# A change to a kernel

A Trainium2 kernel in raw Bass for eight cores. Each change is traced through the code before it is run; then its result is given, and at the end why.

## The kernel

This version passes the check below. Parts that the changes do not touch are left out, as marked.

~~~python
from contextlib import ExitStack
import numpy as np
import ml_dtypes
import concourse.bass as bass
import concourse.mybir as mybir
from concourse.bass_utils import run_bass_kernel_spmd
F32 = mybir.dt.float32
BF16 = mybir.dt.bfloat16
AX = mybir.AxisListType.X
AF = mybir.ActivationFunctionType
ALU = mybir.AluOpType
NT = 64
NQ = 32
KR = 4
NS = KR * NQ
LAST = (KR - 1) * NQ
EPS = 1e-5
ISQ = 1.0 / 32.0
NXN = 12
FOLD_AT = {2: 1, 3: 3, 4: 3, 5: 3, 6: 3, 7: 3}
def folds_before(g):
    return sum(n for k, n in FOLD_AT.items() if k < g)
def chunk_piece(q):
    a, b = q * 10 // 16, (q + 1) * 10 // 16
    return a if b > a and a < 16 else None
class Arena:
    def __init__(self, nc, at):
        self.nc, self.at = nc, at
    def new(self, name, shape, dt):
        size = int(np.prod(shape[1:])) * (2 if dt == BF16 else 4)
        t = self.nc.alloc_sbuf_tensor_at(name, shape, dt, offset=self.at)
        self.at += (size + 31) // 32 * 32
        return t
def landed(e, sems, i):
    n = len(sems)
    e.wait_ge(sems[i % n], 16 * (i // n + 1))
def out_rows(h):
    return np.concatenate([np.arange(128 * i + 64 * h, 128 * i + 64 * h + 64) for i in range(NT)])
def build():
    nc = bass.Bass("TRN2", target_bir_lowering=False)
    def dram_in(n, s, dt=F32):
        return nc.dram_tensor(n, s, dt, kind="ExternalInput").ap()
    def scratch(n, s, dt=F32):
        return nc.dram_tensor(n, s, dt, kind="Internal").ap()
    x_d = dram_in("x", [8192, 1024])
    wp0_d, wdT_d, wcN_d, wcT_d, wrT_d, wT_d, wq_d, wk_d, wvT_d = (
        dram_in(n, [1024, 1024]) for n in ("wp0", "wdT", "wcN", "wcT", "wrT", "wT", "wq", "wk", "wvT"))
# ... lines 48 to 58 left out
    out_d = nc.dram_tensor("out", [4096, 1024], F32, kind="ExternalOutput").ap()
# ... lines 60 to 63 left out
    ident, ones_f = cf[:, 0:128], cf[:, 145:273]
    bqT, bkT, Dcol = cf[:, 128:136], cf[:, 136:144], cf[:, 144:145]
    sel2 = cf[0:2, 273:275]
    L_b, ones_b = cb[:, 0:128], cb[:, 131:259]
# ... lines 68 to 76 left out
    mv2 = [base.new(f"mv2_{p}", [128, 6], F32) for p in range(2)]
    mv3 = [base.new(f"mv3_{p}", [128, 6], F32) for p in range(2)]
    mv4 = [base.new(f"mv4_{p}", [128, 4], F32) for p in range(2)]
    bqh = base.new("bqh", [128, 8, 2], BF16)
# ... lines 81 to 89 left out
    alp = base.new("alp", [128, 4], F32)
    W_eff = base.new("W_eff", [128, 8, 1024], BF16)
    bf_bc = base.new("bf_bc", [128, 1024], F32)
    zone1 = base.at
    z1 = Arena(nc, zone1)
    W_dd = z1.new("W_dd", [128, 8, 1024], BF16)
    WrT = z1.new("WrT", [128, 8, 1024], BF16)
    xr = [z1.new(f"xr{p}", [128, 1024], F32) for p in range(6)]
    A1_bc = z1.new("A1_bc", [128, 1024], F32)
    bd_bc = z1.new("bd_bc", [128, 1024], F32)
    zone2 = z1.at
    z2 = Arena(nc, zone2)
    R2 = z2.new("R2", [128, 1024], F32)
    BC = z2.new("BC", [128, 1024], F32)
    pass_at = z2.at
    p1 = Arena(nc, pass_at)
    Wp0 = p1.new("Wp0", [128, 8, 1024], BF16)
    WdT = p1.new("WdT", [128, 8, 1024], BF16)
    stage_at = p1.at
    stg = [p1.new(f"stg{p}", [128, 1024], F32) for p in range(2)]
    prod = nc.alloc_sbuf_tensor_at("prod", [128, 3712], F32, offset=stage_at)
    p1.at = stage_at + 3712 * 4
    xn_at = p1.at
    xn1 = [p1.new(f"xn1_{p}", [128, 1024], BF16) for p in range(NXN)]
    diag = nc.alloc_sbuf_tensor_at("diag", [128, 8, 128], F32, offset=xn_at)
    junk1 = nc.alloc_sbuf_tensor_at("junk1", [128, 512], F32, offset=xn_at + 6 * 2048)
    s_hi = nc.alloc_sbuf_tensor_at("s_hi", [128, 8, 128], BF16, offset=xn_at + 4 * 2048)
    s_lo = nc.alloc_sbuf_tensor_at("s_lo", [128, 8, 128], BF16, offset=xn_at + 5 * 2048)
    racc = p1.new("racc", [128, 3, 512], F32)
    wc_at = p1.at
    WcN = p1.new("WcN", [128, 8, 1024], BF16)
    WcT = p1.new("WcT", [128, 8, 1024], BF16)
    lo = Arena(nc, wc_at + 16384)
    ldT = lo.new("ldT_sb", [100, 4], BF16)
    luT = lo.new("luT_sb", [4, 50], BF16)
    da_sb = lo.new("da_sb", [100, 1024], BF16)
    uaT = lo.new("uaT_sb", [50, 1024], BF16)
    t1 = lo.new("t1", [4, 1024], BF16)
    t2 = lo.new("t2", [50, 1024], BF16)
    over1 = p1.at
    p2 = Arena(nc, pass_at)
    xnb = p2.new("xnb", [128, 1024], BF16)
    xnT = [p2.new(f"xnT{p}", [128, 8, 128], BF16) for p in range(5)]
    D_ = [p2.new(f"dl{p}", [128, 1024], F32) for p in range(2)]
    p2_at, p2.at = p2.at, stage_at
    E_ = [p2.new(f"ea{p}", [128, 1024], F32) for p in range(2)]
# ... lines 136 to 151 left out
    M = nc.alloc_sbuf_tensor_at("M", [128, 8, 1024], BF16, offset=zone1)
# ... lines 153 to 158 left out
    KT = [ch[p].new(f"KT{p}", [128, 8, 2048], BF16) for p in range(2)]
    V = [ch[p].new(f"V{p}", [128, 16, 1024], BF16) for p in range(2)]
# ... lines 161 to 164 left out
    P = [at.new(f"P{p}", [128, 2048], BF16) for p in range(2)]
    PT = [at.new(f"PT{p}", [128, 16, 128], BF16) for p in range(2)]
# ... lines 167 to 183 left out
    END = max(at.at, over1, p2c.at)
    assert END <= 229368, (END, at.at, over1, p2c.at)
    def banks(*named):
        with ExitStack() as st:
            return [st.enter_context(nc.psum_tensor(n, [128, 512 * k], F32)) for n, k in named]
    G0, G1, G2, Srow, G3, G4, G5, rot = banks(("G0", 1), ("G1", 1), ("G2", 1), ("Srow", 1), ("G3", 1),
                                              ("G4", 1), ("G5", 1), ("rot", 1))
    PF, BCp, PZ, PY = banks(("PF", 2), ("BCp", 2), ("PZ", 2), ("PY", 2))
    PU, PCs, LoA, LoB = banks(("PU", 2), ("PCs", 2), ("LoA", 2), ("LoB", 2))
    Pc2, Pc, Ps0, Mq0, Mq1, Mq2, Mq3 = banks(("Pc2", 2), ("Pc", 1), ("Ps0", 1), ("Mq0", 1), ("Mq1", 1),
                                             ("Mq2", 1), ("Mq3", 1))
    Mq = [Mq0, Mq1, Mq2, Mq3]
    PS, PV, EP = banks(("PS", 4), ("PV", 2), ("EP", 2))
    S = nc.alloc_semaphore
    def ring(n, k):
        return [S(f"{n}{p}") for p in range(k)]
    cb_ld, cf_ld, row_ld, eps_v = S("cb_ld"), S("cf_ld"), S("row_ld"), S("eps_v")
    lora_ld, wfold_ld, wc_ld = S("lora_ld"), S("wfold_ld"), S("wc_ld")
    stg_ld = ring("stg_ld", 2)
    stg_p = S("stg_p")
    wqk_ld, wv_ld, bv_ld = S("wqk_ld"), S("wv_ld"), S("bv_ld")
    lora_mm, lora_cp = S("lora_mm"), S("lora_cp")
    x_ld = ring("x_ld", 6)
    bs1_v, mv1_v, r1_s, nm1_v, xn1_s = S("bs1_v"), S("mv1_v"), S("r1_s"), S("nm1_v"), S("xn1_s")
    g02_mm, g35_mm = S("g02_mm"), S("g35_mm")
    ra_mm, rb_mm, rc_mm, ra_v, rb_v, rc_v = (S(n) for n in ("ra_mm", "rb_mm", "rc_mm", "ra_v", "rb_v", "rc_v"))
    f_mm, f_cp, r1a_s = S("f_mm"), S("f_cp"), S("r1a_s")
    srow_cp, scol_mm, scol_v, shl_v = S("srow_cp"), S("scol_mm"), S("scol_v"), S("shl_v")
    row_v, prod_v, rsum_v, diag_v = S("row_v"), S("prod_v"), S("rsum_v"), S("diag_v")
    cs_mm, uc_mm, bc_v, r2_v = S("cs_mm"), S("uc_mm"), S("bc_v"), S("r2_v")
    xnb_s, z_mm, zb_v, e_s, dl_s = S("xnb_s"), S("z_mm"), S("zb_v"), S("e_s"), S("dl_s")
    xnT_ld = ring("xnT_ld", 1)
    da_p, ea_s, t_p, g_v, u1_v, u_p = S("da_p"), S("ea_s"), S("t_p"), S("g_v"), S("u1_v"), S("u_p")
    y_mm, c_mm, cs_v, x1_v, x1b_p = S("y_mm"), S("c_mm"), S("cs_v"), S("x1_v"), S("x1b_p")
    bs2_v, mv2_v, r2a_s, r2b_s, n2_s, xn2_s = (S(n) for n in ("bs2_v", "mv2_v", "r2a_s", "r2b_s", "n2_s", "xn2_s"))
    m3_v, e3_v, q3_s, r3a_s, r3b_s, n3_s, xn3_s = (S(n) for n in ("m3_v", "e3_v", "q3_s", "r3a_s", "r3b_s", "n3_s", "xn3_s"))
    xn2T_ld = ring("xn2T_ld", 1)
    ff_mm, x2_v = S("ff_mm"), S("x2_v")
    x2_st = ring("x2_st", 2)
    xn3_st = ring("xn3_st", 2)
    m_mm, m_cp, bq_v, bk_v, dot_v = S("m_mm"), S("m_cp"), S("bq_v"), S("bk_v"), S("dot_v")
    c_done, c2_done, s0_mm, ccol_v, c2_v, s0_v = (S(n) for n in ("c_done", "c2_done", "s0_mm", "ccol_v", "c2_v", "s0_v"))
    xqT_ld = ring("xqT_ld", 2)
    xg_ld = ring("xg_ld", 2)
    q_mm, q_cp, kq_v, kap_v = S("q_mm"), S("q_cp"), S("kq_v"), S("kap_v")
    q_st = ring("q_st", 2)
    KT_ld, V_ld = ring("KT_ld", 2), ring("V_ld", 2)
    qT_ld = ring("qT_ld", 3)
    s_mm, mx_v, mm_v, nbk_v, nb_v, al_s, ex_s, l_v = (S(n) for n in (
        "s_mm", "mx_v", "mm_v", "nbk_v", "nb_v", "al_s", "ex_s", "l_v"))
    rl_v, alp_v = S("rl_v"), S("alp_v")
    PT_ld = ring("PT_ld", 2)
    pv_mm, z_v = S("pv_mm"), S("z_v")
    z_st, zl_ld = ring("z_st", 2), ring("zl_ld", 2)
    zp_p, znT_ld = S("zp_p"), ring("znT_ld", 2)
    wv_mm, x2l_ld, x2b_p, x3_v = S("wv_mm"), ring("x2l_ld", 2), S("x2b_p"), S("x3_v")
    bs4_v, mv4_v, r4a_s, r4b_s, nm4_v, xn4_s = (S(n) for n in ("bs4_v", "mv4_v", "r4a_s", "r4b_s", "nm4_v", "xn4_s"))
    xn4T_ld = ring("xn4T_ld", 2)
    x3f_p, f2_mm, ot_v = S("x3f_p"), S("f2_mm"), S("ot_v")
    o_st = ring("o_st", 2)
    def product(t, out, lhs, rhs, sem):
        for h in range(2):
            for k in range(8):
                ins = t.matmul(out[:, h * 512:(h + 1) * 512], lhs(k), rhs(k, h), start=(k == 0), stop=(k == 7))
        ins.then_inc(sem, 1)
    def halves(w):
        return lambda k, h: w[:, k, h * 512:(h + 1) * 512]
    def tensor_lora(t):
        t.wait_ge(lora_ld, 64)
        for h in range(2):
            ins = t.matmul(LoA[0:4, h * 512:(h + 1) * 512], ldT[:, :], da_sb[:, h * 512:(h + 1) * 512],
                           start=True, stop=True)
        ins.then_inc(lora_mm, 1)
        t.wait_ge(lora_cp, 1)
        for h in range(2):
            ins = t.matmul(LoB[0:50, h * 512:(h + 1) * 512], luT[:, :], t1[:, h * 512:(h + 1) * 512],
                           start=True, stop=True)
        ins.then_inc(lora_mm, 1)
        t.wait_ge(lora_cp, 2)
    def tensor_lora_block(t, m):
        lo_ps = (LoA, LoB)[m % 2]
        if m >= 2:
            t.wait_ge(lora_cp, 2 + m - 1)
        for h in range(2):
            ins = t.matmul(lo_ps[:, h * 512:(h + 1) * 512], t2[:, m * 128:(m + 1) * 128],
                           uaT[:, h * 512:(h + 1) * 512], start=True, stop=True)
        ins.then_inc(lora_mm, 1)
    def tensor_pass1(t):
        t.wait_ge(cb_ld, 16)
        tensor_lora(t)
        fold = 0
        def block(ps, c0, n, i, row, col, first, last):
            xn = xn1[i % NXN]
            return t.matmul(ps[:, c0:c0 + n], xn[:, row * 128:(row + 1) * 128], xn[:, col * 128:col * 128 + n],
                            start=first, stop=last)
        def rows_0_1(i):
            t.wait_ge(xn1_s, i + 1)
            xn = xn1[i % NXN]
            block(G0, 0, 512, i, 0, 0, i == 0, i == NT - 1)
            block(G1, 0, 512, i, 0, 4, i == 0, i == NT - 1)
            block(G2, 0, 512, i, 1, 1, i == 0, i == NT - 1)
            t.matmul(Srow[0:2, :], half0, xn[:, 0:512], start=(i == 0), stop=False)
            return t.matmul(Srow[0:2, :], half1, xn[:, 512:1024], start=False, stop=(i == NT - 1))
        def rows_2_4(i):
            block(G3, 0, 512, i, 2, 2, i == 0, i == NT - 1)
            block(G4, 0, 512, i, 3, 3, i == 0, i == NT - 1)
            return block(G5, 0, 512, i, 4, 4, i == 0, i == NT - 1)
        def rotating(g, parts, sem):
            for row, col, c0, n in parts:
                for i in range(8 * g, 8 * g + 8):
                    ins = block(rot, c0, n, i, row, col, i == 8 * g, i == 8 * g + 7)
            ins.then_inc(sem, 1)
        def fold_half(u):
            m, h = u // 2, u % 2
            if u == 0:
                t.wait_ge(wfold_ld, 64)
            for k in range(8):
                ins = t.matmul(rot[:, :], Wp0[:, k, m * 128:(m + 1) * 128], WdT[:, k, h * 512:(h + 1) * 512],
                               start=(k == 0), stop=(k == 7))
            ins.then_inc(f_mm, 1)
        for g in range(8):
            nf = FOLD_AT.get(g, 0)
            for i in range(8 * g, 8 * g + 4):
                rows_0_1(i)
                if g == 0:
                    tensor_lora_block(t, 2 * i)
                    tensor_lora_block(t, 2 * i + 1)
            if nf == 3:
                t.wait_ge(rc_v, g)
                fold_half(fold)
                fold += 1
            for i in range(8 * g + 4, 8 * g + 8):
                ins = rows_0_1(i)
            if g == 7:
                ins.then_inc(g02_mm, 1)
            if g == 0:
                t.wait_ge(lora_cp, 10)
            else:
                t.wait_ge(rc_v, g)
                if fold > 0:
                    t.wait_ge(f_cp, fold)
            rotating(g, ((1, 5, 0, 384), (3, 7, 384, 128)), ra_mm)
            rows_2_4(8 * g)
            rows_2_4(8 * g + 1)
            t.wait_ge(ra_v, g + 1)
            if nf == 3:
# ... lines 330 to 351 left out
    def column_sum(t):
        t.wait_ge(srow_cp, 1)
        t.wait_ge(cf_ld, 16)
        for j in range(4):
            ins = t.matmul(Srow[:, 2 * j:2 * j + 2], s_row[:, j * 128:(j + 1) * 128], sel2, start=True, stop=True)
        ins.then_inc(scol_mm, 1)
    def tensor_sums(t):
        t.wait_ge(shl_v, 2)
        t.wait_ge(row_v, 1)
        t.wait_ge(prod_v, 3)
        for h in range(2):
            for j, s_ in enumerate((s_hi, s_lo)):
                for k in range(8):
                    ins = t.matmul(PCs[:, h * 512:(h + 1) * 512], s_[:, k, :], WcT[:, k, h * 512:(h + 1) * 512],
                                   start=(j == 0 and k == 0), stop=(j == 1 and k == 7))
        ins.then_inc(cs_mm, 1)
    PRODS = []
# ... lines 369 to 374 left out
    def tensor_uc(t):
        started = [False, False]
        t.wait_ge(row_v, 3)
        for j, (at_, first, n) in enumerate(PRODS):
            t.wait_ge(prod_v, j + 1)
            while n > 0:
# ... lines 381 to 389 left out
    def tensor_delta(t, i):
        landed(t, xnT_ld, i)
        if i == 0:
            t.wait_ge(prod_v, 5)
            t.wait_ge(row_v, 5)
            t.wait_ge(f_cp, 16)
        elif i == 1:
            t.wait_ge(zb_v, 1)
        else:
            t.wait_ge(cs_v, i - 1)
        product(t, PZ, lambda k: xnT[i % 5][:, k, :], halves(W_dd), z_mm)
    def tensor_total(t, i):
        t.wait_ge(g_v, i + 1)
        t.wait_ge(zb_v, min(i + 2, NT))
        for h in range(2):
            ins = t.matmul(PZ[:, h * 512:(h + 1) * 512], ones_b, g_[i % 2][:, h * 512:(h + 1) * 512],
                           start=True, stop=True)
        ins.then_inc(c_mm, 1)
    def tensor_y(t, i):
        if i == 0:
            t.wait_ge(stg_p, 8)
            t.wait_ge(rc_v, 8)
            t.wait_ge(prod_v, 6)
            t.wait_ge(row_v, 6)
        else:
            t.wait_ge(x1_v, i)
        for h in range(2):
            for k in range(8):
                t.matmul(PY[:, h * 512:(h + 1) * 512], xnT[i % 5][:, k, :], WrT[:, k, h * 512:(h + 1) * 512],
                         start=(k == 0), stop=False)
        t.wait_ge(g_v, i + 1)
        for h in range(2):
            ins = t.matmul(PY[:, h * 512:(h + 1) * 512], L_b, g_[i % 2][:, h * 512:(h + 1) * 512],
                           start=False, stop=True)
        ins.then_inc(y_mm, 1)
    def tensor_ffn(t, i):
        landed(t, xn2T_ld, i)
        if i == 0:
            t.wait_ge(stg_p, 16)
            t.wait_ge(r2_v, 1)
        else:
            t.wait_ge(x2_v, i)
        product(t, PF, lambda k: xn2T[i % 2][:, k, :], halves(W_eff), ff_mm)
    def tensor_fold_qk(t, u):
        m, h = u // 2, u % 2
        if u == 0:
            t.wait_ge(wqk_ld, 256)
        if u < 2:
            t.wait_ge(cs_v, NT - 1)
        elif u < 8:
            t.wait_ge(m_cp, u - 1)
        elif u in (10, 11):
            t.wait_ge(x1_v, NT)
        elif u < 10:
            t.wait_ge(m_cp, u - 1)
        else:
            t.wait_ge(m_cp, u - 3)
        ps = Mq[u % 2] if u < 8 else Mq[u % 4]
        for k in range(8):
            ins = t.matmul(ps[:, :], Wq[:, k, m * 128:(m + 1) * 128], Wk[:, k, h * 512:(h + 1) * 512],
                           start=(k == 0), stop=(k == 7))
        ins.then_inc(m_mm, 1)
    def tensor_pass2(t):
        for n in range(-4, NT):
# ... lines 454 to 459 left out
            if n + 4 < NT:
                tensor_delta(t, n + 4)
            else:
                tensor_fold_qk(t, 2 * (n + 4 - NT))
                tensor_fold_qk(t, 2 * (n + 4 - NT) + 1)
            if n >= 0:
                tensor_ffn(t, n)
    def tensor_queries(t):
        for u in range(8, 16):
            tensor_fold_qk(t, u)
        t.wait_ge(bq_v, 2)
        t.wait_ge(u1_v, NT)
        for e in range(8):
            for k in range(8):
# ... lines 474 to 492 left out
    def tensor_attention(t):
# ... lines 494 to 521 left out
        def project(q):
            landed(t, znT_ld, q)
            if q == 0:
                t.wait_ge(wv_ld, 128)
            if q >= 2:
                t.wait_ge(ot_v, q - 1)
                t.wait_ge(x3_v, q)
            elif q == 1:
                t.wait_ge(x3_v, 1)
            product(t, EP, lambda k: znT[q % 2][:, k, :], halves(WvT), wv_mm)
        def ffn(q):
            landed(t, xn4T_ld, q)
            t.wait_ge(x3_v, min(q + 2, NQ))
            if q > 0:
                t.wait_ge(ot_v, q)
            product(t, EP, lambda k: xn4T[q % 2][:, k, :], halves(W_eff), f2_mm)
        for n in range(-2, NS + 3):
            if n + 2 < NS:
# ... lines 540 to 544 left out
            if LAST <= n - 1 < NS:
                project(n - 1 - LAST)
    def stats(v, src, st, bs_v, done, out, out_v):
        v.bn_stats(st[:, 0:6], src[:, 0:512]).then_inc(bs_v, 1)
        v.bn_stats(st[:, 6:12], src[:, 512:1024]).then_inc(bs_v, 1)
        v.wait_ge(bs_v, done)
        v.bn_aggr(out, st[:, :]).then_inc(out_v, 1)
    def vector_pass1(v):
        v.memset(s_eps[:, :], EPS).then_inc(eps_v, 1)
        v.memset(rp[:, :, :], 0.0).then_inc(eps_v, 1)
        def add_rot(g, j, mm, sem):
            v.wait_ge(mm, g + 1)
            if g == 0:
                v.tensor_copy(racc[:, j, :], rot[:, :]).then_inc(sem, 1)
            else:
                v.wait_ge(sem, g)
                v.tensor_add(racc[:, j, :], racc[:, j, :], rot[:, :]).then_inc(sem, 1)
        for b in range(NT // 2):
            for i in (2 * b, 2 * b + 1):
                landed(v, x_ld, i)
                stats(v, xr[i % 6], bst[i % 4], bs1_v, 2 * i + 2, mv1[:, i, :], mv1_v)
            if b >= 4 and b % 4 == 0:
                add_rot(b // 4 - 1, 0, ra_mm, ra_v)
            if b >= 5 and b % 4 == 1:
                add_rot(b // 4 - 1, 1, rb_mm, rb_v)
            if b >= 6 and b % 4 == 2:
                add_rot(b // 4 - 1, 2, rc_mm, rc_v)
            v.wait_ge(r1_s, 2 * b + 2)
            v.scalar_tensor_tensor(nm1[:, 2 * b:2 * b + 2], mv1[:, 2 * b:2 * b + 2, 0], -1.0, r1[:, 2 * b:2 * b + 2],
                                   ALU.mult, ALU.mult).then_inc(nm1_v, 2)
        def row_part(j, src, a, b, n):
            v.wait_ge(row_v, j)
            v.scalar_tensor_tensor(junk1[:, 0:n], src, 1.0, WcN[:, a, b * 128:b * 128 + n], ALU.mult, ALU.mult,
                                   accum_out=rp[:, a, ROWS_OF[a]:ROWS_OF[a] + 1]).then_inc(row_v, 1)
            ROWS_OF[a] += 1
        def product_part(j, src, a):
            at_, first, n = PRODS[j]
            v.tensor_mul(prod[:, at_:at_ + n], src, WcT[:, a, first:first + n]).then_inc(prod_v, 1)
        ROWS_OF = [0] * 8
        v.wait_ge(wc_ld, 64)
        v.wait_ge(stg_p, 16)
        v.wait_ge(g02_mm, 1)
        v.wait_ge(eps_v, 2)
        add_rot(7, 0, ra_mm, ra_v)
        product_part(0, G0[:, :], 0)
        product_part(1, G1[:, :], 0)
        product_part(2, G2[:, 128:512], 1)
        row_part(0, G2[:, :], 1, 1, 512)
        v.wait_ge(scol_mm, 1)
        v.tensor_copy(scol[:, 0:4], Srow[:, 0:8:2]).then_inc(scol_v, 1)
# ... lines 595 to 629 left out
    def vector_tables(v):
        v.wait_ge(row_ld, 80)
        v.wait_ge(cs_mm, 1)
        v.tensor_mul(BCp[:, :], BC[:, :], PCs[:, :]).then_inc(bc_v, 1)
        v.wait_ge(uc_mm, 1)
        v.tensor_mul(R2[:, :], R2[:, :], PU[:, :]).then_inc(r2_v, 1)
    def vector_pass2(v):
        def x2_add(i):
            v.wait_ge(ff_mm, i + 1)
            v.wait_ge(x1b_p, i + 1)
            if i >= 2:
                if i - 2 < NT:
                    landed(v, x2_st, i - 2)
                v.wait_ge(xn3_s, i - 1)
            m = mv3[i % 2]
            v.scalar_tensor_tensor(x2[i % 2][:, :], PF[:, :], 1.0, x1b[i % 2][:, :], ALU.mult, ALU.add,
                                   accum_out=m[:, 0:1]).then_inc(x2_v, 1)
            v.wait_ge(x2_v, i + 1)
            v.scalar_tensor_tensor(m[:, 4:5], m[:, 0:1], -1.0 / 1048576.0, m[:, 0:1], ALU.mult,
                                   ALU.mult).then_inc(m3_v, 1)
            v.wait_ge(m3_v, i + 1)
            v.tensor_scalar_add(m[:, 4:5], m[:, 4:5], EPS).then_inc(e3_v, 1)
        def scaled(i):
            v.wait_ge(dl_s, i + 1)
            if i == 0:
                v.wait_ge(bc_v, 1)
            if i >= 2:
                v.wait_ge(y_mm, i - 1)
                v.wait_ge(c_mm, i - 1)
            v.tensor_mul(g_[i % 2][:, :], D_[i % 2][:, :], BCp[:, :]).then_inc(g_v, 1)
        def x1_add(i):
            v.wait_ge(y_mm, i + 1)
            v.wait_ge(u_p, i + 1)
            if i >= 2:
                v.wait_ge(xn2_s, i - 1)
                v.wait_ge(x1b_p, i - 1)
            v.tensor_add(x1[i % 2][:, :], PY[:, :], E_[i % 2][:, :]).then_inc(x1_v, 1)
        def running(i):
            landed(v, x_ld, NT + i)
            if i == 0:
                v.tensor_copy(u1b[:, :], xr[(NT + i) % 6][:, :]).then_inc(u1_v, 1)
            else:
                v.wait_ge(cs_v, i)
                v.wait_ge(u_p, i)
                v.tensor_add(u1b[:, :], Cs[:, :], xr[(NT + i) % 6][:, :]).then_inc(u1_v, 1)
        def carry(i):
            v.wait_ge(c_mm, i + 1)
            if i == 0:
                v.tensor_copy(Cs[:, :], PZ[:, :]).then_inc(cs_v, 1)
            else:
                v.tensor_add(Cs[:, :], Cs[:, :], PZ[:, :]).then_inc(cs_v, 1)
        def stats2(i):
            v.wait_ge(x1_v, i + 1)
            stats(v, x1[i % 2], bst[2 + i % 2], bs2_v, 2 * i + 2, mv2[i % 2][:, 0:2], mv2_v)
        def delta_in(i):
            v.wait_ge(z_mm, i + 1)
            if i >= 2:
                v.wait_ge(da_p, i - 1)
            v.tensor_add(D_[i % 2][:, :], PZ[:, :], bd_bc[:, :]).then_inc(zb_v, 1)
        def prepare_qk():
            v.tensor_copy(bqh[:, :, 0], bqT).then_inc(bq_v, 1)
            v.wait_ge(bq_v, 1)
            v.tensor_sub(bqh[:, :, 1], bqT, bqh[:, :, 0]).then_inc(bq_v, 1)
            v.tensor_mul(dotb[:, 0:8], bqT, bkT).then_inc(dot_v, 1)
            v.wait_ge(dot_v, 1)
            v.reduce_sum(dotb[:, 8:9], dotb[:, 0:8], AX).then_inc(dot_v, 1)
        for n in range(-4, NT + 1):
            if n == -3:
                vector_tables(v)
            if n >= 1:
                x2_add(n - 1)
            if 0 <= n + 2 < NT - 1:
                carry(n + 2)
            if 0 <= n + 3 < NT:
                running(n + 3)
                scaled(n + 3)
            if 0 <= n + 2 < NT:
                x1_add(n + 2)
            if 0 <= n + 2 < NT:
                stats2(n + 2)
            if n + 4 < NT:
                delta_in(n + 4)
            if n == 8:
                prepare_qk()
    def vector_queries(v):
# ... lines 715 to 735 left out
    def vector_attention(v):
        def maxima(m, h):
            v.wait_ge(s_mm, 4 * m + 2 * h + 2)
            v.reduce_max(mxs[:, m % 4, h:h + 1], PS[:, h * 1024:(h + 1) * 1024], AX).then_inc(mx_v, 1)
# ... lines 740 to 789 left out
        def x3_add(q):
            v.wait_ge(wv_mm, q + 1)
            v.wait_ge(x2b_p, q + 1)
            if q >= 2:
                v.wait_ge(xn4_s, q - 1)
                v.wait_ge(x3f_p, q - 1)
            v.tensor_add(x3[q % 2][:, :], EP[:, :], x2l[q % 2][:, :]).then_inc(x3_v, 1)
            v.wait_ge(x3_v, q + 1)
            stats(v, x3[q % 2], bst[q % 2], bs4_v, 2 * q + 2, mv4[q % 2][:, 0:2], mv4_v)
        def shift4(q):
            v.wait_ge(r4b_s, q + 1)
            m = mv4[q % 2]
            v.scalar_tensor_tensor(m[:, 3:4], m[:, 0:1], -1.0, m[:, 2:3], ALU.mult, ALU.mult).then_inc(nm4_v, 1)
        def out_add(q):
            v.wait_ge(f2_mm, q + 1)
            v.wait_ge(x3f_p, q + 1)
            if q >= 2:
                landed(v, o_st, q - 2)
            v.tensor_add(ot[q % 2][:, :], EP[:, :], x3f[q % 2][:, :]).then_inc(ot_v, 1)
        for n in range(-2, NS + 4):
# ... lines 810 to 823 left out
                normalizer(n + 2)
            if LAST <= n < NS:
                sums(n)
    def inv_std(s, src, out, sem_a, sem_b, count, inc):
        s.activation(out, src, AF.Ln, bias=s_eps[:, :]).then_inc(sem_a, inc)
        s.wait_ge(sem_a, count)
        s.activation(out, out, AF.Exp, scale=-0.5).then_inc(sem_b, inc)
    def scalar_pass1(s):
        s.preload_act_table_set("natural_log_exp_and_others")
        s.wait_ge(lora_mm, 1)
        s.copy(t1[:, :], LoA[0:4, :]).then_inc(lora_cp, 1)
        s.wait_ge(lora_mm, 2)
        s.copy(t2[:, :], LoB[0:50, :]).then_inc(lora_cp, 1)
        s.wait_ge(eps_v, 1)
        def lora_block(m):
            s.wait_ge(lora_mm, 3 + m)
            s.copy(W_eff[:, m, :], (LoA, LoB)[m % 2][:, :]).then_inc(lora_cp, 1)
        def fold_copy(u):
            m, h = u // 2, u % 2
            s.wait_ge(f_mm, u + 1)
            s.copy(W_dd[:, m, h * 512:(h + 1) * 512], rot[:, :]).then_inc(f_cp, 1)
        fold = 0
        for b in range(NT // 2 + 4):
            if b < NT // 2:
                s.wait_ge(mv1_v, 2 * b + 2)
                inv_std(s, mv1[:, 2 * b:2 * b + 2, 1], r1[:, 2 * b:2 * b + 2], r1a_s, r1_s, 2 * b + 2, 2)
                s.wait_ge(nm1_v, 2 * b + 2)
                for i in (2 * b, 2 * b + 1):
                    if i >= NXN:
                        s.wait_ge(rc_mm, (i - NXN) // 8 + 1)
                    s.activation(xn1[i % NXN][:, :], xr[i % 6][:, :], AF.Identity, bias=nm1[:, i:i + 1],
                                 scale=r1[:, i:i + 1]).then_inc(xn1_s, 1)
            if b < 2:
                for m in range(4 * b, 4 * b + 4):
                    lora_block(m)
            g, k = b // 4, b % 4
            if k == 2 and FOLD_AT.get(g, 0) == 3:
                fold_copy(fold)
                fold += 1
            if b == NT // 2:
                s.wait_ge(g02_mm, 1)
                s.copy(s_row[:, :], Srow[0:2, :]).then_inc(srow_cp, 1)
            if k == 0 and FOLD_AT.get(g - 1, 0) == 3:
                fold_copy(fold)
                fold += 1
            if k == 1 and FOLD_AT.get(g - 1, 0) >= 1:
                fold_copy(fold)
                fold += 1
    def scalar_pass2(s):
        def normal1(i):
            landed(s, x_ld, NT + i)
            if i >= 1:
                landed(s, xnT_ld, i - 1)
            s.activation(xnb[:, :], xr[(NT + i) % 6][:, :], AF.Identity, bias=nm1[:, i:i + 1],
                         scale=r1[:, i:i + 1]).then_inc(xnb_s, 1)
        def softplus(i):
            s.wait_ge(zb_v, i + 1)
            s.activation(D_[i % 2][:, :], D_[i % 2][:, :], AF.Exp).then_inc(e_s, 1)
            s.wait_ge(e_s, i + 1)
            s.activation(D_[i % 2][:, :], D_[i % 2][:, :], AF.Ln, bias=1.0).then_inc(dl_s, 1)
        def decay(i):
            s.wait_ge(da_p, i + 1)
            s.activation(E_[i % 2][:, :], E_[i % 2][:, :], AF.Exp).then_inc(ea_s, 1)
        def normal2(i):
            s.wait_ge(mv2_v, i + 1)
            m = mv2[i % 2]
            s.activation(m[:, 3:4], m[:, 0:1], AF.Identity, scale=-1.0).then_inc(n2_s, 1)
            inv_std(s, m[:, 1:2], m[:, 2:3], r2a_s, r2b_s, i + 1, 1)
            s.wait_ge(r2b_s, i + 1)
            s.activation(m[:, 4:5], m[:, 3:4], AF.Identity, scale=m[:, 2:3]).then_inc(n2_s, 1)
            s.wait_ge(n2_s, 2 * i + 2)
            if i >= 1:
                landed(s, xn2T_ld, i - 1)
            s.activation(xn2b[:, :], x1[i % 2][:, :], AF.Identity, bias=m[:, 4:5],
                         scale=m[:, 2:3]).then_inc(xn2_s, 1)
        def rstd3(i):
            m = mv3[i % 2]
            s.wait_ge(x2_v, i + 1)
            if i >= 1:
                s.wait_ge(q3_s, i)
            s.activation(sq3[:, :], x2[i % 2][:, :], AF.Square, accum_out=m[:, 1:2]).then_inc(q3_s, 1)
            s.activation(m[:, 3:4], m[:, 0:1], AF.Identity, scale=-1.0 / 1024.0).then_inc(n3_s, 1)
            s.wait_ge(q3_s, i + 1)
            s.wait_ge(e3_v, i + 1)
            s.activation(m[:, 2:3], m[:, 1:2], AF.Ln, bias=m[:, 4:5], scale=1.0 / 1024.0).then_inc(r3a_s, 1)
            s.wait_ge(r3a_s, i + 1)
            s.activation(m[:, 2:3], m[:, 2:3], AF.Exp, scale=-0.5).then_inc(r3b_s, 1)
            s.wait_ge(r3b_s, i + 1)
            s.activation(m[:, 5:6], m[:, 3:4], AF.Identity, scale=m[:, 2:3]).then_inc(n3_s, 1)
        def normal3(i):
            s.wait_ge(n3_s, 2 * i + 2)
            m = mv3[i % 2]
            if i >= 2:
                landed(s, xn3_st, i - 2)
            s.activation(xn3b[i % 2][:, :], x2[i % 2][:, :], AF.Identity, bias=m[:, 5:6],
                         scale=m[:, 2:3]).then_inc(xn3_s, 1)
        def fold_qk_copy(u):
            m, h = u // 2, u % 2
            s.wait_ge(m_mm, u + 1)
            ps = Mq[u % 2] if u < 8 else Mq[u % 4]
            s.copy(M[:, m, h * 512:(h + 1) * 512], ps[:, :]).then_inc(m_cp, 1)
        for n in range(-6, NT + 1):
            if n >= 1:
                rstd3(n - 1)
                normal3(n - 1)
            if 0 <= n + 3 < NT:
                decay(n + 3)
            if n + 6 < NT:
                normal1(n + 6)
            if 0 <= n + 2 < NT:
                normal2(n + 2)
            if 0 <= n + 4 < NT:
                softplus(n + 4)
            if NT - 4 <= n < NT:
                fold_qk_copy(2 * (n - NT + 4))
                fold_qk_copy(2 * (n - NT + 4) + 1)
        for u in range(8, 16):
            fold_qk_copy(u)
    def scalar_queries(s):
        s.wait_ge(ccol_v, 2)
        for j in range(8):
            if j >= 2:
                landed(s, q_st, j - 2)
            for e in range(8):
                v_ = 8 * j + e
                s.wait_ge(q_mm, v_ + 1)
                s.activation(qo[j % 2][:, :, e, :], Mq[v_ % 4][:, :], AF.Identity, bias=c_col[:, e:e + 1],
                             scale=1.0).then_inc(q_cp, 1)
    def scalar_attention(s):
        def probs(m):
            r, q, c = m // NQ, m % NQ, m % 4
            s.wait_ge(nb_v, m + 1)
            if r > 0:
                s.activation(al[:, c:c + 1], nb[(r - 1) % 2][:, q:q + 1], AF.Exp, bias=nb[r % 2][:, q:q + 1],
                             scale=-1.0).then_inc(al_s, 1)
            if m >= 2:
                landed(s, PT_ld, m - 2)
            acc = l_run[:, q:q + 1] if r == 0 else ls[:, c:c + 1]
            s.activation(P[m % 2][:, :], PS[:, :], AF.Exp, bias=nb[r % 2][:, q:q + 1], scale=ISQ,
                         accum_out=acc).then_inc(ex_s, 1)
        def normal4(q):
            s.wait_ge(mv4_v, q + 1)
            m = mv4[q % 2]
            inv_std(s, m[:, 1:2], m[:, 2:3], r4a_s, r4b_s, q + 1, 1)
            s.wait_ge(nm4_v, q + 1)
            if q >= 2:
                landed(s, xn4T_ld, q - 2)
            s.activation(xn4[q % 2][:, :], x3[q % 2][:, :], AF.Identity, bias=m[:, 3:4],
                         scale=m[:, 2:3]).then_inc(xn4_s, 1)
        for n in range(-2, NS + 2):
            if LAST <= n - 2 < NS:
                normal4(n - 2 - LAST)
            if n + 2 < NS:
                probs(n + 2)
    def rows_of(w_d, k0, k1):
        return w_d[k0 * 128:k1 * 128, :].rearrange("(k p) c -> p k c", p=128)
    def gpsimd_pass1(g):
        for out, src in ((ldT, ldT_d), (da_sb, da_d), (luT, luT_d), (uaT, uaT_d)):
            g.dma_start(out=out[:, :], in_=src[:, :]).then_inc(lora_ld, 16)
        g.wait_ge(xn1_s, 2)
        for k in (0, 4):
            g.dma_start(out=Wp0[:, k:k + 4, :], in_=rows_of(wp0_d, k, k + 4)).then_inc(wfold_ld, 16)
        g.wait_ge(xn1_s, 8)
        for k in (0, 4):
            g.dma_start(out=WdT[:, k:k + 4, :], in_=rows_of(wdT_d, k, k + 4)).then_inc(wfold_ld, 16)
        g.wait_ge(lora_mm, 10)
        for j, (w, w_d, k) in enumerate(((WcT, wcT_d, 0), (WcT, wcT_d, 4), (WcN, wcN_d, 0), (WcN, wcN_d, 4))):
            g.wait_ge(xn1_s, 18 + 4 * j)
            g.dma_start(out=w[:, k:k + 4, :], in_=rows_of(w_d, k, k + 4)).then_inc(wc_ld, 16)
        g.wait_ge(cf_ld, 16)
        g.wait_ge(lora_cp, 10)
        def take(u):
            landed(g, stg_ld, u)
            if u < 8:
                g.tensor_scalar_mul(WrT[:, u, :], stg[u % 2][:, :], Dcol).then_inc(stg_p, 1)
            else:
                g.tensor_add(W_eff[:, u - 8, :], W_eff[:, u - 8, :], stg[u % 2][:, :]).then_inc(stg_p, 1)
        for u in range(16):
            src = (wrT_d, wT_d)[u // 8]
            k = u % 8
            g.wait_ge(xn1_s, 32 + 2 * u)
            if u >= 2:
                g.wait_ge(stg_p, u - 1)
            g.dma_start(out=stg[u % 2][:, :], in_=src[k * 128:(k + 1) * 128, :]).then_inc(stg_ld[u % 2], 16)
            if u >= 1:
                take(u - 1)
        take(15)
    def gpsimd_pass2(g):
        def decay_in(i):
            g.wait_ge(dl_s, i + 1)
            if i >= 2:
                g.wait_ge(x1_v, i - 1)
            g.tensor_mul(E_[i % 2][:, :], D_[i % 2][:, :], A1_bc[:, :]).then_inc(da_p, 1)
        def x1_bias(i):
            g.wait_ge(x1_v, i + 1)
            if i >= 2:
                g.wait_ge(x2_v, i - 1)
            g.tensor_add(x1b[i % 2][:, :], x1[i % 2][:, :], bf_bc[:, :]).then_inc(x1b_p, 1)
        def decay_out(i):
            g.wait_ge(ea_s, i + 1)
            if i == 0:
                g.wait_ge(r2_v, 1)
            g.tensor_mul(E_[i % 2][:, :], E_[i % 2][:, :], R2[:, :]).then_inc(t_p, 1)
        def with_x(i):
            g.wait_ge(u1_v, i + 1)
            g.wait_ge(t_p, i + 1)
            g.tensor_add(E_[i % 2][:, :], E_[i % 2][:, :], u1b[:, :]).then_inc(u_p, 1)
        for n in range(-3, NT):
            if n + 3 < NT:
                if n == -3:
                    g.wait_ge(uc_mm, 1)
                    g.wait_ge(row_ld, 80)
                decay_in(n + 3)
            if 0 <= n + 1 < NT:
                if n + 3 < NT:
                    g.wait_ge(u1_v, n + 4)
                x1_bias(n + 1)
            if n + 3 < NT:
                decay_out(n + 3)
                with_x(n + 3)
            if 4 <= n < 20:
                k = (n - 4) // 2
                w, w_d = ((Wq, wq_d), (Wk, wk_d))[n % 2]
                g.dma_start(out=w[:, k, :], in_=w_d[k * 128:(k + 1) * 128, :]).then_inc(wqk_ld, 16)
    def load_v(g, c, j):
        g.dma_start(out=V[c % 2][:, j, :], in_=sc_xn3[16 * c + j, :, :]).then_inc(V_ld[c % 2], 16)
    def load_qT(g, m):
        if m >= 3:
            g.wait_ge(s_mm, 4 * (m - 2))
        if m < NQ and m % 4 == 0:
            landed(g, q_st, m // 4)
        g.dma_start(out=qT[m % 3][:, :, :], in_=sc_qT[m % NQ, :, :]).then_inc(qT_ld[m % 3], 16)
    def gpsimd_queries(g):
# ... lines 1057 to 1082 left out
        def x2_load(q):
            if q >= 2:
                g.wait_ge(x3_v, q - 1)
            if q == 0:
                g.wait_ge(pv_mm, LAST)
                for p in range(2):
                    g.wait_ge(x2_st[p], 16 * NT // 2)
            g.dma_start(out=x2l[q % 2][:, :], in_=sc_x2[q, :, :]).then_inc(x2l_ld[q % 2], 16)
# ... lines 1091 to 1134 left out
    def load_x(y, l):
        if 6 <= l < NT + 6:
            y.wait_ge(xn1_s, l - 5)
        elif l >= NT + 6:
            y.wait_ge(u1_v, l - NT - 5)
        i = l % NT
        y.dma_start(out=xr[l % 6][:, :], in_=x_d[i * 128:(i + 1) * 128, :]).then_inc(x_ld[l % 6], 16)
    def sync_pass1(y):
        load_x(y, 0)
        load_x(y, 1)
        y.dma_start(out=cb[:, :], in_=cb_d[:, :]).then_inc(cb_ld, 16)
        for l in range(2, 6):
            load_x(y, l)
        y.dma_start(out=cf[:, :], in_=cf_d[:, :]).then_inc(cf_ld, 16)
        for l in range(6, NT):
            load_x(y, l)
            if 20 <= l < 25:
                dst, r = ((A1_bc, 0), (R2, 1), (BC, 1), (bd_bc, 2), (bf_bc, 3))[l - 20]
                y.dma_start(out=dst[:, :], in_=rows_d[r:r + 1, :].to_broadcast([128, 1024])).then_inc(row_ld, 16)
    def sync_pass2(y):
        def flip1(i):
            y.wait_ge(xnb_s, i + 1)
            if i == 0:
                y.wait_ge(f_mm, 16)
            if i >= 5:
                y.wait_ge(y_mm, i - 4)
            y.dma_start_transpose(out=xnT[i % 5][:, :, :], in_=xnb[:, :]).then_inc(xnT_ld[0], 16)
        def flip2(i):
            y.wait_ge(xn2_s, i + 1)
            if i >= 2:
                y.wait_ge(ff_mm, i - 1)
            y.dma_start_transpose(out=xn2T[i % 2][:, :, :], in_=xn2b[:, :]).then_inc(xn2T_ld[0], 16)
# ... lines 1167 to 1184 left out
    def flip_keys(y, c, j):
        y.dma_start_transpose(out=KT[c % 2][:, :, j * 128:(j + 1) * 128],
                              in_=sc_xn3[16 * c + j, :, :]).then_inc(KT_ld[c % 2], 16)
    def sync_queries(y):
        y.wait_ge(y_mm, NT)
        for p in range(2):
            y.wait_ge(xn3_st[p], 16 * NT // 2)
        for j in range(8):
            if j >= 2:
                y.wait_ge(q_mm, 8 * (j - 1))
            for i in range(8):
                y.dma_start_transpose(out=xqT[j % 2][:, :, i * 64:(i + 1) * 64],
                                      in_=sc_xn3[8 * j + i, 0:64, :]).then_inc(xqT_ld[j % 2], 16)
            flip_keys(y, 0, 2 * j)
            flip_keys(y, 0, 2 * j + 1)
    def sync_attention(y):
        def flip_p(n):
            y.wait_ge(ex_s, n + 1)
            if n >= 2:
                y.wait_ge(pv_mm, n - 1)
            else:
                y.wait_ge(kap_v, 1)
            y.dma_start_transpose(out=PT[n % 2][:, :, :], in_=P[n % 2][:, :]).then_inc(PT_ld[n % 2], 16)
        def flip_xn4(q):
            y.wait_ge(xn4_s, q + 1)
            if q >= 2:
                y.wait_ge(f2_mm, q - 1)
            y.dma_start_transpose(out=xn4T[q % 2][:, :, :], in_=xn4[q % 2][:, :]).then_inc(xn4T_ld[q % 2], 16)
        def flip_z(q):
            y.wait_ge(z_v, LAST + q + 1)
            if q >= 2:
                y.wait_ge(wv_mm, q - 1)
            y.dma_start_transpose(out=znT[q % 2][:, :, :], in_=zn[q % 2][:, :]).then_inc(znT_ld[q % 2], 16)
# ... lines 1218 to 1235 left out
        def _(t):
            tensor_pass1(t)
            tensor_sums(t)
            tensor_pass2(t)
            tensor_queries(t)
            tensor_attention(t)
        @blk.vector
        def _(v):
            vector_pass1(v)
            vector_pass2(v)
            vector_queries(v)
            vector_attention(v)
        @blk.scalar
        def _(s):
            scalar_pass1(s)
            scalar_pass2(s)
            scalar_queries(s)
            scalar_attention(s)
        @blk.gpsimd
        def _(g):
            gpsimd_pass1(g)
            gpsimd_pass2(g)
            gpsimd_queries(g)
            gpsimd_attention(g)
        @blk.sync
        def _(y):
            sync_pass1(y)
            sync_pass2(y)
            sync_queries(y)
            sync_attention(y)
            for p in range(2):
                y.wait_ge(o_st[p], 16 * NQ // 2)
# ... lines 1268 to 1271 left out
    def arr(n):
        return np.asarray(inputs[n], f32)
# ... lines 1274 to 1307 left out
def kernel(**inputs):
    in_maps = make_inmaps(inputs)
    nc = build()
    res = run_bass_kernel_spmd(nc, in_maps, core_ids=list(range(8)))
    out = np.empty((4, 8192, 1024), np.float32)
    for c in range(8):
        out[c // 2, out_rows(c % 2)] = np.asarray(res.results[c]["out"], np.float32)
    return out
~~~

## The check

Each version is built for the chip and then run in the instruction-level simulator with its race detector on. The run must end, and the outputs must be finite and agree with the reference within bounds. A version can fail by a data race, a semaphore race, a deadlock, NaN or inf, wrong values, a read of memory that it has not written, or a refusal by the build. The simulator fills memory that was never written with NaN and refuses most reads of bytes that still belong to an earlier tile.

## Change 1, to the kernel above

~~~diff
--- before.py
+++ after.py
@@ -106,7 +106,7 @@
     Wp0 = p1.new("Wp0", [128, 8, 1024], BF16)
     WdT = p1.new("WdT", [128, 8, 1024], BF16)
     stage_at = p1.at
-    stg = [p1.new(f"stg{p}", [128, 1024], F32) for p in range(2)]
+    stg = [p1.new(f"stg{p}", [128, 1024], F32) for p in range(3)]
     prod = nc.alloc_sbuf_tensor_at("prod", [128, 3712], F32, offset=stage_at)
     p1.at = stage_at + 3712 * 4
     xn_at = p1.at
@@ -198,11 +198,11 @@
     def ring(n, k):
         return [S(f"{n}{p}") for p in range(k)]
     cb_ld, cf_ld, row_ld, eps_v = S("cb_ld"), S("cf_ld"), S("row_ld"), S("eps_v")
-    lora_ld, wfold_ld, wc_ld = S("lora_ld"), S("wfold_ld"), S("wc_ld")
-    stg_ld = ring("stg_ld", 2)
+    lora_ld = S("lora_ld")
+    stg_ld = ring("stg_ld", 3)
     stg_p = S("stg_p")
     wqk_ld, wv_ld, bv_ld = S("wqk_ld"), S("wv_ld"), S("bv_ld")
-    lora_mm, lora_cp = S("lora_mm"), S("lora_cp")
+    lora_mm, lora_cp, lora_v = S("lora_mm"), S("lora_cp"), S("lora_v")
     x_ld = ring("x_ld", 6)
     bs1_v, mv1_v, r1_s, nm1_v, xn1_s = S("bs1_v"), S("mv1_v"), S("r1_s"), S("nm1_v"), S("xn1_s")
     g02_mm, g35_mm = S("g02_mm"), S("g35_mm")
@@ -248,29 +248,31 @@
         ins.then_inc(sem, 1)
     def halves(w):
         return lambda k, h: w[:, k, h * 512:(h + 1) * 512]
-    def tensor_lora(t):
+    def tensor_lora_down(t):
         t.wait_ge(lora_ld, 64)
         for h in range(2):
             ins = t.matmul(LoA[0:4, h * 512:(h + 1) * 512], ldT[:, :], da_sb[:, h * 512:(h + 1) * 512],
                            start=True, stop=True)
         ins.then_inc(lora_mm, 1)
+    def tensor_lora_up(t):
         t.wait_ge(lora_cp, 1)
         for h in range(2):
             ins = t.matmul(LoB[0:50, h * 512:(h + 1) * 512], luT[:, :], t1[:, h * 512:(h + 1) * 512],
                            start=True, stop=True)
         ins.then_inc(lora_mm, 1)
-        t.wait_ge(lora_cp, 2)
     def tensor_lora_block(t, m):
         lo_ps = (LoA, LoB)[m % 2]
-        if m >= 2:
-            t.wait_ge(lora_cp, 2 + m - 1)
+        t.wait_ge(lora_cp, 2)
+        if m >= 2 and m % 2 == 0:
+            t.wait_ge(lora_cp, 2 + m // 2)
+        if m >= 2 and m % 2 == 1:
+            t.wait_ge(lora_v, m // 2)
         for h in range(2):
             ins = t.matmul(lo_ps[:, h * 512:(h + 1) * 512], t2[:, m * 128:(m + 1) * 128],
                            uaT[:, h * 512:(h + 1) * 512], start=True, stop=True)
         ins.then_inc(lora_mm, 1)
     def tensor_pass1(t):
         t.wait_ge(cb_ld, 16)
-        tensor_lora(t)
         fold = 0
         def block(ps, c0, n, i, row, col, first, last):
             xn = xn1[i % NXN]
@@ -296,7 +298,7 @@
         def fold_half(u):
             m, h = u // 2, u % 2
             if u == 0:
-                t.wait_ge(wfold_ld, 64)
+                t.wait_ge(stg_p, 16)
             for k in range(8):
                 ins = t.matmul(rot[:, :], Wp0[:, k, m * 128:(m + 1) * 128], WdT[:, k, h * 512:(h + 1) * 512],
                                start=(k == 0), stop=(k == 7))
@@ -305,19 +307,24 @@
             nf = FOLD_AT.get(g, 0)
             for i in range(8 * g, 8 * g + 4):
                 rows_0_1(i)
-                if g == 0:
-                    tensor_lora_block(t, 2 * i)
-                    tensor_lora_block(t, 2 * i + 1)
+                if i == 1:
+                    tensor_lora_down(t)
+                if i == 3:
+                    tensor_lora_up(t)
             if nf == 3:
                 t.wait_ge(rc_v, g)
                 fold_half(fold)
                 fold += 1
             for i in range(8 * g + 4, 8 * g + 8):
                 ins = rows_0_1(i)
+            if g == 0:
+                for m in range(8):
+                    tensor_lora_block(t, m)
             if g == 7:
                 ins.then_inc(g02_mm, 1)
             if g == 0:
-                t.wait_ge(lora_cp, 10)
+                t.wait_ge(lora_cp, 6)
+                t.wait_ge(lora_v, 4)
             else:
                 t.wait_ge(rc_v, g)
                 if fold > 0:
@@ -407,7 +414,7 @@
         ins.then_inc(c_mm, 1)
     def tensor_y(t, i):
         if i == 0:
-            t.wait_ge(stg_p, 8)
+            t.wait_ge(stg_p, 48)
             t.wait_ge(rc_v, 8)
             t.wait_ge(prod_v, 6)
             t.wait_ge(row_v, 6)
@@ -425,7 +432,6 @@
     def tensor_ffn(t, i):
         landed(t, xn2T_ld, i)
         if i == 0:
-            t.wait_ge(stg_p, 16)
             t.wait_ge(r2_v, 1)
         else:
             t.wait_ge(x2_v, i)
@@ -572,6 +578,10 @@
             v.wait_ge(r1_s, 2 * b + 2)
             v.scalar_tensor_tensor(nm1[:, 2 * b:2 * b + 2], mv1[:, 2 * b:2 * b + 2, 0], -1.0, r1[:, 2 * b:2 * b + 2],
                                    ALU.mult, ALU.mult).then_inc(nm1_v, 2)
+            if b == 3:
+                for m in (1, 3, 5, 7):
+                    v.wait_ge(lora_mm, 3 + m)
+                    v.tensor_copy(W_eff[:, m, :], LoB[:, :]).then_inc(lora_v, 1)
         def row_part(j, src, a, b, n):
             v.wait_ge(row_v, j)
             v.scalar_tensor_tensor(junk1[:, 0:n], src, 1.0, WcN[:, a, b * 128:b * 128 + n], ALU.mult, ALU.mult,
@@ -581,8 +591,7 @@
             at_, first, n = PRODS[j]
             v.tensor_mul(prod[:, at_:at_ + n], src, WcT[:, a, first:first + n]).then_inc(prod_v, 1)
         ROWS_OF = [0] * 8
-        v.wait_ge(wc_ld, 64)
-        v.wait_ge(stg_p, 16)
+        v.wait_ge(stg_p, 48)
         v.wait_ge(g02_mm, 1)
         v.wait_ge(eps_v, 2)
         add_rot(7, 0, ra_mm, ra_v)
@@ -644,6 +653,8 @@
             m = mv3[i % 2]
             v.scalar_tensor_tensor(x2[i % 2][:, :], PF[:, :], 1.0, x1b[i % 2][:, :], ALU.mult, ALU.add,
                                    accum_out=m[:, 0:1]).then_inc(x2_v, 1)
+        def mean3(i):
+            m = mv3[i % 2]
             v.wait_ge(x2_v, i + 1)
             v.scalar_tensor_tensor(m[:, 4:5], m[:, 0:1], -1.0 / 1048576.0, m[:, 0:1], ALU.mult,
                                    ALU.mult).then_inc(m3_v, 1)
@@ -702,6 +713,9 @@
                 carry(n + 2)
             if 0 <= n + 3 < NT:
                 running(n + 3)
+            if n >= 1:
+                mean3(n - 1)
+            if 0 <= n + 3 < NT:
                 scaled(n + 3)
             if 0 <= n + 2 < NT:
                 x1_add(n + 2)
@@ -830,14 +844,7 @@
         s.activation(out, out, AF.Exp, scale=-0.5).then_inc(sem_b, inc)
     def scalar_pass1(s):
         s.preload_act_table_set("natural_log_exp_and_others")
-        s.wait_ge(lora_mm, 1)
-        s.copy(t1[:, :], LoA[0:4, :]).then_inc(lora_cp, 1)
-        s.wait_ge(lora_mm, 2)
-        s.copy(t2[:, :], LoB[0:50, :]).then_inc(lora_cp, 1)
         s.wait_ge(eps_v, 1)
-        def lora_block(m):
-            s.wait_ge(lora_mm, 3 + m)
-            s.copy(W_eff[:, m, :], (LoA, LoB)[m % 2][:, :]).then_inc(lora_cp, 1)
         def fold_copy(u):
             m, h = u // 2, u % 2
             s.wait_ge(f_mm, u + 1)
@@ -853,9 +860,16 @@
                         s.wait_ge(rc_mm, (i - NXN) // 8 + 1)
                     s.activation(xn1[i % NXN][:, :], xr[i % 6][:, :], AF.Identity, bias=nm1[:, i:i + 1],
                                  scale=r1[:, i:i + 1]).then_inc(xn1_s, 1)
-            if b < 2:
-                for m in range(4 * b, 4 * b + 4):
-                    lora_block(m)
+            if b == 1:
+                s.wait_ge(lora_mm, 1)
+                s.copy(t1[:, :], LoA[0:4, :]).then_inc(lora_cp, 1)
+            if b == 2:
+                s.wait_ge(lora_mm, 2)
+                s.copy(t2[:, :], LoB[0:50, :]).then_inc(lora_cp, 1)
+            if b == 3:
+                for m in (0, 2, 4, 6):
+                    s.wait_ge(lora_mm, 3 + m)
+                    s.copy(W_eff[:, m, :], LoA[:, :]).then_inc(lora_cp, 1)
             g, k = b // 4, b % 4
             if k == 2 and FOLD_AT.get(g, 0) == 3:
                 fold_copy(fold)
@@ -896,13 +910,15 @@
                 landed(s, xn2T_ld, i - 1)
             s.activation(xn2b[:, :], x1[i % 2][:, :], AF.Identity, bias=m[:, 4:5],
                          scale=m[:, 2:3]).then_inc(xn2_s, 1)
-        def rstd3(i):
+        def square3(i):
             m = mv3[i % 2]
             s.wait_ge(x2_v, i + 1)
             if i >= 1:
                 s.wait_ge(q3_s, i)
             s.activation(sq3[:, :], x2[i % 2][:, :], AF.Square, accum_out=m[:, 1:2]).then_inc(q3_s, 1)
             s.activation(m[:, 3:4], m[:, 0:1], AF.Identity, scale=-1.0 / 1024.0).then_inc(n3_s, 1)
+        def rstd3(i):
+            m = mv3[i % 2]
             s.wait_ge(q3_s, i + 1)
             s.wait_ge(e3_v, i + 1)
             s.activation(m[:, 2:3], m[:, 1:2], AF.Ln, bias=m[:, 4:5], scale=1.0 / 1024.0).then_inc(r3a_s, 1)
@@ -924,12 +940,14 @@
             s.copy(M[:, m, h * 512:(h + 1) * 512], ps[:, :]).then_inc(m_cp, 1)
         for n in range(-6, NT + 1):
             if n >= 1:
+                square3(n - 1)
+            if n + 6 < NT:
+                normal1(n + 6)
+            if n >= 1:
                 rstd3(n - 1)
                 normal3(n - 1)
             if 0 <= n + 3 < NT:
                 decay(n + 3)
-            if n + 6 < NT:
-                normal1(n + 6)
             if 0 <= n + 2 < NT:
                 normal2(n + 2)
             if 0 <= n + 4 < NT:
@@ -980,34 +998,35 @@
     def gpsimd_pass1(g):
         for out, src in ((ldT, ldT_d), (da_sb, da_d), (luT, luT_d), (uaT, uaT_d)):
             g.dma_start(out=out[:, :], in_=src[:, :]).then_inc(lora_ld, 16)
+        def ask(u):
+            src = (wp0_d, wdT_d, wcT_d, wcN_d, wT_d, wrT_d)[u // 8]
+            k = u % 8
+            if u >= 3:
+                g.wait_ge(stg_p, u - 2)
+            g.dma_start(out=stg[u % 3][:, :], in_=src[k * 128:(k + 1) * 128, :]).then_inc(stg_ld[u % 3], 16)
+        def take(u):
+            k = u % 8
+            if u == 16:
+                g.wait_ge(lora_mm, 10)
+            if u == 32:
+                g.wait_ge(lora_cp, 6)
+                g.wait_ge(lora_v, 4)
+                g.wait_ge(cf_ld, 16)
+            landed(g, stg_ld, u)
+            st = stg[u % 3]
+            if u < 32:
+                g.tensor_copy((Wp0, WdT, WcT, WcN)[u // 8][:, k, :], st[:, :]).then_inc(stg_p, 1)
+            elif u < 40:
+                g.tensor_add(W_eff[:, k, :], W_eff[:, k, :], st[:, :]).then_inc(stg_p, 1)
+            else:
+                g.tensor_scalar_mul(WrT[:, k, :], st[:, :], Dcol).then_inc(stg_p, 1)
         g.wait_ge(xn1_s, 2)
-        for k in (0, 4):
-            g.dma_start(out=Wp0[:, k:k + 4, :], in_=rows_of(wp0_d, k, k + 4)).then_inc(wfold_ld, 16)
-        g.wait_ge(xn1_s, 8)
-        for k in (0, 4):
-            g.dma_start(out=WdT[:, k:k + 4, :], in_=rows_of(wdT_d, k, k + 4)).then_inc(wfold_ld, 16)
-        g.wait_ge(lora_mm, 10)
-        for j, (w, w_d, k) in enumerate(((WcT, wcT_d, 0), (WcT, wcT_d, 4), (WcN, wcN_d, 0), (WcN, wcN_d, 4))):
-            g.wait_ge(xn1_s, 18 + 4 * j)
-            g.dma_start(out=w[:, k:k + 4, :], in_=rows_of(w_d, k, k + 4)).then_inc(wc_ld, 16)
-        g.wait_ge(cf_ld, 16)
-        g.wait_ge(lora_cp, 10)
-        def take(u):
-            landed(g, stg_ld, u)
-            if u < 8:
-                g.tensor_scalar_mul(WrT[:, u, :], stg[u % 2][:, :], Dcol).then_inc(stg_p, 1)
-            else:
-                g.tensor_add(W_eff[:, u - 8, :], W_eff[:, u - 8, :], stg[u % 2][:, :]).then_inc(stg_p, 1)
-        for u in range(16):
-            src = (wrT_d, wT_d)[u // 8]
-            k = u % 8
-            g.wait_ge(xn1_s, 32 + 2 * u)
+        for u in range(48):
+            ask(u)
             if u >= 2:
-                g.wait_ge(stg_p, u - 1)
-            g.dma_start(out=stg[u % 2][:, :], in_=src[k * 128:(k + 1) * 128, :]).then_inc(stg_ld[u % 2], 16)
-            if u >= 1:
-                take(u - 1)
-        take(15)
+                take(u - 2)
+        take(46)
+        take(47)
     def gpsimd_pass2(g):
         def decay_in(i):
             g.wait_ge(dl_s, i + 1)
@@ -1033,10 +1052,9 @@
                 if n == -3:
                     g.wait_ge(uc_mm, 1)
                     g.wait_ge(row_ld, 80)
+                g.wait_ge(u1_v, n + 4)
                 decay_in(n + 3)
             if 0 <= n + 1 < NT:
-                if n + 3 < NT:
-                    g.wait_ge(u1_v, n + 4)
                 x1_bias(n + 1)
             if n + 3 < NT:
                 decay_out(n + 3)
~~~

### Trace

1. The hunks, in order.
- `stg` goes from two to three [128,1024] fp32 tiles at `stage_at`, under `prod`.
- `wfold_ld` and `wc_ld` go; `stg_ld` becomes a ring of 3; `lora_v` is new.
- `tensor_lora` splits into down (after tile 1) and up (after tile 3). The eight blocks move to the end of group 0's `rows_0_1`, gated by `lora_cp` and `lora_v`.
- `fold_half` waits `stg_p` 16; `tensor_y` waits 48; `tensor_ffn` loses its `stg_p` wait.
- Vector copies odd `W_eff` blocks at b == 3 and waits `stg_p` 48 after its loop; `mean3` leaves `x2_add`.
- Scalar copies t1 at b=1, t2 at b=2, even blocks at b=3; `rstd3` splits, and `normal1` moves between the halves.
- GpSimd streams 48 weight pieces through `stg`; its `u1_v` wait moves ahead of `decay_in`.

2. Space. Three tiles take 3*4096 = 12288 bytes; `p1.at = stage_at + 3712 * 4` reserves 14848. `xn_at` does not move. `stg[2]` lies within `prod`'s bytes, and every printed `prod` write follows `v.wait_ge(stg_p, 48)`, which follows the last read of any `stg`. `E_[0]`, at `stage_at`, is first written after `g.wait_ge(uc_mm, 1)`.

3. Staging ring. Trip u=0 asks slot 0, u=1 slot 1, u=2 slot 2 and then takes 0. At u=3, `g.wait_ge(stg_p, u - 2)` needs 1, which take(0) gives, and slot 0 is reloaded after its reader finished. Trip 24 needs `stg_p` 22, given by take(21), the previous user of slot 0. At u=47, slot 2 needs 45, from take(44). Then takes 46 and 47 bring `stg_p` to 48. `landed` on piece 24 wants sem 0 at 16*9 = 144. Piece 27 uses that semaphore only after take(24), so two transfers never share one in flight; the Trainium skill, in "DMA: Bandwidth & Descriptors", names that sharing as the hazard.

4. Does a staged write meet a live tile? `WcT` starts at `wc_at + 16384`, where ldT, luT, da_sb, uaT, t1 and t2 live. Piece 16 is its first write, behind `lora_mm` 10: down 1, up 2, blocks 3 to 10. All readers of those operands are then complete, and the t1/t2 writers precede them through `lora_cp`. `Wp0`, `WdT` and `WcN` take pieces 0-15 and 24-31 with nothing on them in pass 1. Pieces 32-39 modify `W_eff`, behind `lora_cp` 6 and `lora_v` 4, so both halves are written. `Dcol` needs `cf_ld` 16, waited at u=32. The copies are fp32 SBUF to bf16 SBUF on GpSimd, with no PSUM operand.

5. LoRA banks. LoA is banks 4-5 (G3, G4) and LoB banks 6-7 (G5, rot); `rows_0_1` uses 0-3. Block 0 waits `lora_cp` 2, so the t1 and t2 reads are over. Block 2 waits cp 3 (even block 0 copied), block 3 waits `lora_v` 1, block 6 cp 5, block 7 `lora_v` 3. Each producer bumps only its own semaphore, so a count cannot be met by the other engine. `rotating` and `rows_2_4` come after cp 6 and v 4, which closes both PSUM pairs. While Scalar reads 4-5 and Vector reads 6-7, the banks differ, as the Trainium skill's "PSUM — Partial Sum Buffer" requires.

6. Can these waits lock? Tile 1 comes from Scalar b=0; down follows it, and t1 is copied after tiles 2 and 3 in b=1. Up follows tile 3; t2 is copied in b=2. Blocks follow tile 7, produced in b=3 before the Scalar block copies. Vector's b=3 copies come after `nm1` for tiles 6 and 7. At block 2 the PE needs only Scalar's copy of block 0, whose `lora_mm` 3 is already up; at block 7 it needs Vector's third copy. All move.

7. Weight consumers. `fold_half(0)` waits 16 = Wp0 plus WdT; pieces 0-15 need no PE progress beyond `xn1_s` 2. `WcT` and `WcN` are read by Vector after 48, and `tensor_sums` waits `prod_v` 3, hence after 48. Is `tensor_ffn(0)` now unguarded against `W_eff`? It waits xn2T tile 0, so xn2, x1 tile 0 and `y_mm` 1, and `tensor_y(0)` waited 48. The chain holds it. `WrT` is covered by the same 48.

8. `mean3`. It writes `m[:, 4:5]` for i, last read by `rstd3(i-2)`. `x2_add(i)` has already waited `xn3_s` i-1, so `normal3(i-2)` and its predecessors completed. `rstd3(i)` still waits `e3_v` i+1. `n3_s` still gains two per tile, one in each half, matching `2 * i + 2`.

9. Cycle check at n=10. Vector: `x2_add(9)`, `carry(12)`, `running(13)`, `mean3(9)`, `scaled(13)`. `running(13)` needs `u_p` 13, from `with_x(12)` on GpSimd trip 9, which needs `decay(12)` on Scalar trip 9, which needs `rstd3(8)`, so `mean3(8)` on Vector trip 9. This chain points to an earlier trip of Vector. Scalar trip 10: `square3(9)`, `normal1(16)`, `rstd3(9)`. `normal1(16)` needs x tile 16, whose load waits `u1_v` 11, and flip 15, which waits `y_mm` 11; neither needs `normal3(9)`. The sync loop's order of stores, loads and flips is left out (`sync_pass2`), so a store wait ahead of that load cannot be excluded or asserted.

10. GpSimd `u1_v`. At n=-3 it waits 1, from `running(0)`, which needs only the x load after Vector's tables. At n=10 it waits 14 before `decay_in(13)`; `running(13)` was shown not to need trip 10 of GpSimd. `delta_in(14)` needs `da_p` 13, older still. At n=60 it waits 64; from 61 there is no wait. Vector n=64 runs `x2_add(63)` and `mean3(63)`, matched by Scalar's `square3(63)`.

11. Weighing. No fault survives. The riskiest new access is `LoB` reuse between the PE and Vector, closed by `t.wait_ge(lora_v, m // 2)` and `t.wait_ge(lora_v, 4)`; the remaining doubt is the unseen sync order beside the moved `normal1`. The forecast is a pass.

Verdict before the run: it passes the check (chance of passing: 85 in 100).

### Result

The version passed the check.

## Why change 1 passed

A near version deadlocked:

~~~text
DeadlockException: Deadlock detected!
simulate(): machine quiescent with 5 timeline(s) still parked — deadlock:
  Core 0: ACT waits for DVE, DVE waits for PE, PE waits for ACT.
  Core 0: ACT is stuck at I-21344 (EventSemaphore, just before kernel.py:855): nm1_v (Sem123) is 8 and must be >= 10. DVE I-16071 (TensorScalarPtr, kernel.py:574) would add 2, but comes 3 instructions after I-16068, where DVE is stuck; 27 more instructions would add to it.
[cut]
~~~

From that version to this one (the hunks that bear on the fault; 3 others are left out):

~~~diff
--- before.py
+++ after.py
@@ -263,5 +263,9 @@
     def tensor_lora_block(t, m):
         lo_ps = (LoA, LoB)[m % 2]
-        t.wait_ge(lora_cp, max(2, 2 + m - 1))
+        t.wait_ge(lora_cp, 2)
+        if m >= 2 and m % 2 == 0:
+            t.wait_ge(lora_cp, 2 + m // 2)
+        if m >= 2 and m % 2 == 1:
+            t.wait_ge(lora_v, m // 2)
         for h in range(2):
             ins = t.matmul(lo_ps[:, h * 512:(h + 1) * 512], t2[:, m * 128:(m + 1) * 128],
@@ -314,11 +318,12 @@
             for i in range(8 * g + 4, 8 * g + 8):
                 ins = rows_0_1(i)
-                if g == 0:
-                    tensor_lora_block(t, 2 * i - 8)
-                    tensor_lora_block(t, 2 * i - 7)
+            if g == 0:
+                for m in range(8):
+                    tensor_lora_block(t, m)
             if g == 7:
                 ins.then_inc(g02_mm, 1)
             if g == 0:
-                t.wait_ge(lora_cp, 10)
+                t.wait_ge(lora_cp, 6)
+                t.wait_ge(lora_v, 4)
             else:
                 t.wait_ge(rc_v, g)
@@ -574,4 +579,8 @@
             v.scalar_tensor_tensor(nm1[:, 2 * b:2 * b + 2], mv1[:, 2 * b:2 * b + 2, 0], -1.0, r1[:, 2 * b:2 * b + 2],
                                    ALU.mult, ALU.mult).then_inc(nm1_v, 2)
+            if b == 3:
+                for m in (1, 3, 5, 7):
+                    v.wait_ge(lora_mm, 3 + m)
+                    v.tensor_copy(W_eff[:, m, :], LoB[:, :]).then_inc(lora_v, 1)
         def row_part(j, src, a, b, n):
             v.wait_ge(row_v, j)
@@ -861,7 +867,8 @@
                 s.wait_ge(lora_mm, 2)
                 s.copy(t2[:, :], LoB[0:50, :]).then_inc(lora_cp, 1)
-            if b in (3, 4):
-                for m in range(4 * b - 12, 4 * b - 8):
-                    lora_block(m)
+            if b == 3:
+                for m in (0, 2, 4, 6):
+                    s.wait_ge(lora_mm, 3 + m)
+                    s.copy(W_eff[:, m, :], LoA[:, :]).then_inc(lora_cp, 1)
             g, k = b // 4, b % 4
             if k == 2 and FOLD_AT.get(g, 0) == 3:
~~~

The easiest place to break was ScalarE's and VectorE's early rounds against the first rotating group. VectorE at b = 4 runs `add_rot(0, 0, ra_mm, ra_v)`, which waits for `ra_mm` 1, before it writes `nm1` for tiles 8 and 9. `ra_mm` comes from `rotating`, which the PE reaches only after all eight LoRA blocks are evacuated. So every `W_eff` copy on ScalarE must come before its wait for `nm1_v` 10, and every one on VectorE before its wait for `ra_mm` 1.

The near version put copies 4 to 7 in ScalarE's b = 4, behind that wait. After b = 3 `lora_cp` stands at 6, while block 6 waits for 2 + 5 = 7, so the PE likely parks there; the group end wants 10 in any case. The message shows the ring: ACT at `nm1_v` 8 of 10, and DVE three instructions before the b = 4 write. Wait, copy, wait, write fits the `ra_mm` wait, though the excerpt does not name it.

The version that passed makes four copies on ScalarE under `if b == 3:` and four on VectorE, also at b = 3 and after `nm1_v` 8. The PE's `t.wait_ge(lora_cp, 6)` and `t.wait_ge(lora_v, 4)` thus need nothing that either engine does in b = 4 or later. The deciding rule, that an engine issues its waits in program order, comes from the code and the message.

The trace in hindsight. The forecast was right. Step 6 decided it: it places both sets of copies in b = 3 and walks the PE's waits through blocks 2 and 7. It stops one wait short, because the `ra_mm` wait of `add_rot` at b = 4, the link that closed the near version's ring, is not examined. Step 11 ranks `LoB` reuse and the unseen sync order as the risks, not this ring.

One loose claim: step 7's "no PE progress beyond `xn1_s` 2"; `xn1_s` is raised by ScalarE's activations, and pieces 0 to 15 need no PE progress. The other recounted numbers hold: 12288 and 14848 bytes, 144, 45, 48, and `u1_v` 14 and 64.

Step 9 left `sync_pass2` open. The pass settles that doubt for the simulator; a chip run is not run.

To carry over. When PSUM evacuations are moved to later rounds of an engine's loop, check that none sits behind a wait whose producer first waits for a matmul that those evacuations gate; here `nm1_v` through `ra_mm`.
